# A change to a kernel

A Trainium2 kernel in raw Bass. Each change is traced through the code before it is run; then its result is given, and at the end why.

## The inputs

From the reference program:

~~~python
kernel_name = 'mk_flamingo_gated_d1_seqx_r4_f1c723'
~~~

The reference program's inputs, by name, type and shape:

~~~text
x: float32 [4, 512, 512]
ctx_1024: float32 [4, 512, 256]
g_xattn: float32 [1]
g_ffn: float32 [1]
L0_xattn_Wq: float32 [128, 256]
L0_xattn_bq: float32 [128]
L0_xattn_Wk: float32 [128, 256]
L0_xattn_bk: float32 [128]
L0_ffn_gate_w: float32 [64, 512]
L0_ffn_w_gate: float32 [64, 512, 352]
L0_ffn_w_up: float32 [64, 512, 352]
L0_ffn_w_down: float32 [64, 352, 512]
L0_ffn_sh_gate: float32 [704, 512]
L0_ffn_sh_up: float32 [704, 512]
L0_ffn_sh_down: float32 [512, 704]
~~~

## The kernel

This version passes the check below. Parts that the changes do not touch are left out, as marked.

~~~python
import concourse.bass as bass
from concourse import mybir
from contextlib import ExitStack
P = 128
B, L, H, C, D = 4, 512, 512, 256, 128
T = B * L
E, F, TOPK, CAP = 64, 352, 6, 128
NT = T // P
NTB = L // P
FSH = 2 * F
ROW = H + E
GU = 4 * F
WALL = 2 * GU + 3 * H
# ... lines 14 to 16 left out
FR = mybir.dt.float32r
I32 = mybir.dt.int32
ALU = mybir.AluOpType
# ... lines 20 to 25 stand in the diff
FOUND = -2.0e38
ABSENT = 3.0e38
FKS = [128, 128, F - 256]
EARLY = [0, 4, 8, 12, 13, 14]
LOOPED = 6
LISTS = 2
SLACK = 4
NXG = 4
UNITS = {"G": slice(0, GU), "U": slice(GU, 2 * GU), "D": slice(2 * GU, WALL)}
PIECES = {"G": [(P, 0, GU)], "U": [(P, GU, 2 * GU)],
          "D": [(P, 2 * GU, 2 * GU + 2 * H), (FKS[2], 2 * GU + 2 * H, WALL)]}
def plan_jobs():
    jobs = [("s", t, h) for t in EARLY for h in range(2)]
    lead = len(jobs)
    rest = [("s", t, h) for t in range(NT) if t not in EARLY for h in range(2)]
# ... lines 41 to 47 left out
class Plan:
    def __init__(self):
        self.jobs, self.lead = plan_jobs()
        jobs = self.jobs
        self.job_of = {j[1]: n for n, j in enumerate(jobs) if j[0] == "e"}
        self.srcs = [j for j in jobs[self.lead:] if j[2] == 0]
        self.src_no = [None if n < self.lead else self.srcs.index((j[0], j[1], 0)) for n, j in enumerate(jobs)]
        self.first_use = {s: self.src_no.index(s) for s in range(len(self.srcs))}
        self.last_use = {s: n for n, s in enumerate(self.src_no) if s is not None}
# ... lines 57 to 59 left out
        self.out_no, k = {}, 0
# ... lines 61 to 65 left out
        self.lists_at = self.lead - LISTS
        self._units()
        self._fetches()
    def place(self, n):
        kind, k, _ = self.jobs[n]
# ... lines 71 to 75 left out
    def _units(self):
        ahead = [(e, u) for e in range(E) for u in ("G", "U", "D")]
        ahead.sort(key=lambda k: (self.job_of[k[0]] - (0 if k[1] == "D" else 1), k[0]))
        self.unit_no = {k: i for i, k in enumerate(ahead)}
        self.low_no = {k: i for i, k in enumerate(k for k in ahead if k[1] == "D" and k[0] >= 2)}
        per_step = 3 * E / (len(self.jobs) - self.lead)
        done = 0
        self.todo = []
        for n in range(len(self.jobs) + 1):
            todo = []
            while ahead and n < len(self.jobs):
                e, u = ahead[0]
                must = n >= self.job_of[e] - (0 if u == "D" else 1)
                if e < 2:
                    may = n >= LOOPED if e == 0 else n > self.lists_at
                else:
                    may = self.job_of[e - 2] + (1 if u == "D" else 0) <= n - 1
                assert may or not must
                if not may or (not must and done >= per_step * (n - self.lead + SLACK)):
                    break
                todo.append(ahead.pop(0))
# ... lines 97 to 124 stand in the diff
        return s if s is not None and self.first_use[s] == n + 1 else None
    def wset(self, n):
        j = self.jobs[n]
        return j[2] if j[0] == "s" else 2 + j[1]
def build(nc, x, xtr, ctxt, gx, gf, wq, bq, wk, bk, gw, wg, wu, wd, sg, su, sd, cst, y, rows):
    ctx = ExitStack()
    plan = Plan()
    jobs, NJ = plan.jobs, len(plan.jobs)
    def sb(stack, name, shape, dt=FP):
        return stack.enter_context(nc.sbuf_tensor(name, shape, dt))
    def sem(name):
        return ctx.enter_context(nc.semaphore(name))
    ident = sb(ctx, "ident", [P, P])[:, :]
    SWH = [sb(ctx, f"SWH{s}", [P, WALL], FR) for s in range(2)]
    SWL = [sb(ctx, f"SWL{s}", [P, WALL], FR) for s in range(2)]
    with ExitStack() as split:
        RA = [sb(split, f"RA{s}", [P, WALL]) for s in range(2)]
    with ExitStack() as early:
        sb(early, "under", [P, WALL])
        xrh = sb(early, "xrh", [P, 512], FR)
        xrl = sb(early, "xrl", [P, 512], FR)
# ... lines 146 to 148 left out
        hEh = sb(early, "hEh", [P, 384], FR)
        hEl = sb(early, "hEl", [P, 384], FR)
# ... lines 151 to 156 stand in the diff
    actx = ExitStack()
    xs0 = sb(actx, "xs0", [P, NTB, H])
    cx1 = sb(actx, "cx1", [P, 2, L])
    wqs = sb(actx, "wqs", [P, 2, D])
    wks = sb(actx, "wks", [P, 2, D])
    QT = sb(actx, "QT", [P, L])
    KT = sb(actx, "KT", [P, L])
    At = sb(actx, "At", [P, NTB, L])
    lTh = sb(actx, "lTh", [P, 4, L], FR)
    lTl = sb(actx, "lTl", [P, 4, L], FR)
    ATh = sb(actx, "ATh", [P, 4, L], FR)
    ATl = sb(actx, "ATl", [P, 4, L], FR)
    xs = [xs0, sb(actx, "xs1", [P, NTB, H])]
    bqk = sb(actx, "bqk", [P, 2])
    gws = sb(actx, "gws", [P, 4, E])
    r2 = sb(actx, "r2", [P, RING, ROW])
    st = sb(actx, "st", [P, 2, NTB, 6])
    mv = sb(actx, "mv", [P, 2, NTB, 2])
    rs = sb(actx, "rs", [P, 3, 5, NTB])
    sm = sb(actx, "sm", [P, 3, NTB])
    cs = sb(actx, "cs", [P, 2 * P + E + 1 + NT])
    base, column = cs[:, P:P + E], cs[:, P + E:2 * P + E]
    spare, tok1 = cs[:, 2 * P + E:2 * P + E + 1], cs[:, 2 * P + E + 1:]
    tri = sb(actx, "tri", [P, P], BF)
    ones = sb(actx, "ones", [P, P], BF)
    v8 = sb(actx, "v8", [P, 2, 8])
    mr = sb(actx, "mr", [P, 2, E])
    rt = sb(actx, "rt", [P, 4, 4])
    mk = sb(actx, "mk", [P, 2, E], BF)
    run = sb(actx, "run", [P, 4, E], BF)
    key = sb(actx, "key", [P, 3, E])
    k8 = sb(actx, "k8", [P, 8])
    li = sb(actx, "li", [P, 2, E])
    acc_of = lambda tile: li[:, tile % 2, :]
    di = sb(actx, "di", [P, TOPK], I32)
# ... lines 192 to 199 stand in the diff
    WH, WL = [None, None], [None, None]
    XG = [sb(ctx, f"XG{i}", [P, ROW]) for i in range(NXG)]
    xTh = [sb(ctx, f"xTh{i}", [P, 512], FR) for i in range(3)]
    xTl = [sb(ctx, f"xTl{i}", [P, 512], FR) for i in range(3)]
    sgl = sb(ctx, "sgl0", [P, F])
    hg = sb(ctx, "hg0", [P, 384])
    hTh = sb(ctx, "hTh0", [P, 384], FR)
    hTl = sb(ctx, "hTl0", [P, 384], FR)
# ... lines 208 to 213 stand in the diff
    def raw_of(w):
        return RA[w] if w < 2 else RW[w % 2]
    def x_of(n):
        if n < LOOPED:
            return xrh, xrl
        return xTh[plan.place(n)], xTl[plan.place(n)]
    def x_of_tile(tile):
        if tile >= NT - NTB:
            return XG[tile - (NT - NTB)][:, 0:512]
# ... lines 223 to 227 left out
    def h_of(n):
        return (sge, hge, hEh, hEl) if n < LOOPED else (sgl, hg, hTh, hTl)
    def out_of(n):
        return obe if n < LOOPED else ob[plan.out_no[n] % 2]
    def banks_of(n):
        return (5, 3) if n < LOOPED else (2 + 2 * (n % 2), 3 + 2 * (n % 2))
    in_x = [sem(f"in_x{i}") for i in range(2)]
    in_ctx = [sem(f"in_ctx{i}") for i in range(2)]
    in_xt = sem("in_xt")
    in_w, in_cst, in_g, in_gw = (sem(f"in_{n}") for n in ("w", "cst", "g", "gw"))
    raw = {(u, i): sem(f"raw{u}{i}") for u in "GUD" for i in range(2)}
    out_z = sem("out_z")
    out_x = [sem(f"out_x{i}") for i in range(2)]
    out_row = [sem(f"out_row{i}") for i in range(RING)]
    xg = [sem(f"xg{i}") for i in range(NXG)]
    xh = [sem(f"xh{i}") for i in range(NXG)]
    acc = sem("acc")
# ... lines 245 to 252 stand in the diff
         "z", "c", "st1", "st2", "mv1", "mv2", "rs", "mx", "rc", "AT", "x2", "v8", "nm", "mr", "mk", "pk",
         "key", "k8", "di", "ci", "ex", "oc", "list", "rr", "ix", "sw", "wl", "xT", "hg", "hT", "pad", "gt"))
    pool_nh, pool_rs1, pool_rs2, pool_lT, pool_run, pool_sc, pool_wl = (
        sem(f"pool_{n}") for n in ("nh", "rs1", "rs2", "lT", "run", "sc", "wl"))
    lists = PS[7][:, 0:E]
    logits, places = PS[7][:, 2 * E:3 * E], PS[7][:, 3 * E:4 * E]
    def raw_in(w, u):
        return (32 if u == "D" else 16) * (w // 2 + 1)
# ... lines 261 to 265 left out
    low_pool_early = {(0, "G"): 1, (0, "D"): 2, (1, "D"): 3}
    def low_pool(w, u):
        return low_pool_early[w, u] if w < 2 else 4 + plan.low_no[w - 2, u]
    def wait_low(g, w, u):
        if (w, u) in low_dve_early:
            g.wait_ge(dve_sw, low_dve_early[w, u])
        elif w >= 2:
            g.wait_ge(dve_wl, low_dve(w, u))
        if w < 2 and (w, u) in low_pool_early or u == "D" and w > 3:
# ... lines 275 to 277 left out
    def wait_fetched(g, s):
        kind = plan.srcs[s][0]
        count = sum(plan.srcs[r][0] == kind for r in range(s % NXG, s + 1, NXG))
        g.wait_ge((xg if kind == "e" else xh)[s % NXG], 16 * count)
    def wait_x(g, tile):
# ... lines 283 to 288 stand in the diff
        g.wait_ge(pool_wl, 3)
    def over_early(g):
        g.wait_ge(pe_lg, NT - NTB)
        g.wait_ge(pe_dn, LOOPED)
        g.wait_ge(acc, 16 * (LOOPED // 2))
# ... lines 294 to 316 left out
    def sync(sp):
# ... lines 318 to 330 left out
        def load_raw(w, u):
# ... lines 332 to 347 left out
            else:
# ... lines 349 to 351 left out
                sp.dma_start(t[0:FKS[2], o + 2 * H:o + 3 * H], d_[256:F, :]).then_inc(s, 16)
        def store_x(b):
            sp.wait_ge(dve_x2, 4 * b + 4)
# ... lines 355 to 370 left out
        sp.dma_start(y[T:ROWS, :], r2[:, RING - 1, 0:H]).then_inc(out_z, 16)
# ... lines 372 to 403 left out
    def tensor(pe):
# ... lines 405 to 416 left out
        def energy(b, m):
            pe.wait_ge(act_qk, 2 * b + 2)
            if b:
                pe.wait_ge(act_ex, 4 * b + m)
            elif m >= 2:
                pe.wait_ge(act_ex, m - 1)
            bank = 2 if b or m % 2 == 0 else 4
            pe.matmul(PS[bank][:, :], QT[:, m * P:(m + 1) * P], KT[:, :], start=True, stop=True).then_inc(pe_en, 1)
        def transpose_at(b, m):
# ... lines 426 to 428 left out
            elif m == 0 and b >= 2:
                wait_x(pe, 4 * (b - 1) - 1)
            for c in range(4):
# ... lines 432 to 442 stand in the diff
            n = 0
            for c in range(4):
                for a, w in ((lTh, ATh), (lTh, ATl), (lTl, ATh)):
                    t = pe.matmul(PS[bank][:, :], a[:, c, i * P:(i + 1) * P], w[:, c, :], start=(n == 0), stop=(n == 11))
                    n += 1
            t.then_inc(pe_xm, 1)
        def route_transpose(b, i):
# ... lines 450 to 453 left out
            for c in range(4):
                t = pe.transpose(PS[0][:, c * P:(c + 1) * P], r2[:, tile % RING, c * P:(c + 1) * P], ident)
# ... lines 456 to 488 left out
        def x_transposes(s):
            wait_fetched(pe, s)
            pe.wait_ge(dve_xT, len(EARLY) + s)
            if s == 0:
                wait_x(pe, NT - 1)
            for c in range(4):
                t = pe.transpose(PS[0][:, c * P:(c + 1) * P], XG[s % NXG][:, c * P:(c + 1) * P], ident)
            t.then_inc(pe_tg, 1)
        def up(n):
            w = plan.wset(n)
            wh, wl = dest(w)
# ... lines 500 to 502 left out
                pe.wait_ge(dve_xT, plan.x_no(n))
            if n == 0 or n == 2:
# ... lines 505 to 511 stand in the diff
            elif n:
                pe.wait_ge(dve_hg, n - 1)
# ... lines 514 to 517 left out
            k = 0
            for c in range(4):
# ... lines 520 to 525 stand in the diff
        def h_transposes(n):
            hg_ = h_of(n)[1]
            pe.wait_ge(dve_hg, n + 1)
            if n == 0 or n == LOOPED:
                pe.wait_ge(dve_pad, 1 + n // LOOPED)
            for c in range(3):
                t = pe.transpose(PS[1][:, c * P:(c + 1) * P], hg_[:, c * P:(c + 1) * P], ident)
            t.then_inc(pe_th, 1)
        def down(n):
            w = plan.wset(n)
            wh, wl = dest(w)
            _, _, hh, hl = h_of(n)
            bank = plan.dbank[n]
            pe.wait_ge(dve_hT, n + 1)
            if w >= 2 or n < 2:
                wait_low(pe, w, "D")
            if plan.first[n]:
                before = [m for m in range(n) if plan.final[m] and plan.dbank[m] == bank]
                if before:
                    pe.wait_ge(act_ob, plan.out_no[before[-1]] + 1)
                elif bank == 7:
                    pe.wait_ge(dve_ix, 2)
            k = 0
            for c in range(3):
                m = FKS[c]
                o = 2 * GU + c * H
                for a, w_ in ((hh, wh), (hh, wl), (hl, wh)):
                    k += 1
                    t = pe.matmul(PS[bank][:, :], a[0:m, c * P:(c + 1) * P], w_[0:m, o:o + H],
                                  start=(k == 1 and plan.first[n]), stop=(k == 9 and plan.final[n]))
            t.then_inc(pe_dn, 1)
# ... lines 557 to 564 left out
        for m in range(NTB):
            transpose_at(0, m)
# ... lines 567 to 578 stand in the diff
                    enlist(b - 1, i - 2, 4 * (b - 1) + i)
                if i >= 1:
                    route_slots(b - 1, i - 1)
# ... lines 582 to 591 stand in the diff
                transpose_at(b + 1, 1)
                if b + 2 < B:
# ... lines 594 to 597 left out
                transpose_at(b + 1, 3)
            if b:
# ... lines 600 to 613 stand in the diff
                enlist(b - 1, 3, 4 * b + 1)
            elif i <= 4:
# ... lines 616 to 627 stand in the diff
        def lT_high(b, i):
            if i == 0:
# ... lines 630 to 633 left out
            act.activation(lTh[:, :, cols], xt[:, :, cols], ACT.Copy).then_inc(act_lT, 1)
        def project(b, k):
# ... lines 636 to 640 left out
            act.activation((QT, KT)[k][:, :], PS[(5, 3)[k]][:, :], ACT.Identity, bias=bqk[:, k:k + 1]).then_inc(act_qk, 1)
        def exponent(b, m):
# ... lines 643 to 646 left out
            bank = 2 if b or m % 2 == 0 else 4
            act.activation(At[:, m, :], PS[bank][:, :], ACT.Exp, bias=sm[:, 0, m:m + 1],
                           accum_out=sm[:, 1, m:m + 1]).then_inc(act_ex, 1)
        def normalise(b, m):
            act.wait_ge(dve_rc, 4 * b + m + 1)
            act.activation(At[:, m, :], At[:, m, :], ACT.Copy, scale=sm[:, 2, m:m + 1]).then_inc(act_at, 1)
        def at_high(b, m):
# ... lines 654 to 657 left out
            act.activation(ATh[:, :, m * P:(m + 1) * P], src, ACT.Copy).then_inc(act_AT, 1)
        def less_mean(b):
            xb = xs[b % 2]
            act.wait_ge(pool_rs1, 9 * (b + 1))
            for i in range(NTB):
                act.activation(xb[:, i, :], xb[:, i, :], ACT.Identity, bias=rs[:, b % 2, 4, i:i + 1]).then_inc(act_xc, 1)
        def layer2(b, tiles):
# ... lines 665 to 669 left out
            for i in tiles:
# ... lines 671 to 676 left out
                act.activation(r2[:, tile % RING, 0:H].rearrange("p (k m) -> p k m", k=4),
                               xs[b % 2][:, i, :].rearrange("p (m k) -> p k m", k=4), ACT.Identity,
                               bias=rs[:, 2, 4, i:i + 1], scale=rs[:, 2, 1, i:i + 1]).then_inc(act_n2, 1)
        def x_high(b, i):
# ... lines 681 to 689 left out
            act.activation(x_of_tile(tile), PS[0][:, :], ACT.Copy).then_inc(act_l2, 1)
            if tile in EARLY:
                if 0 < tile < NT - NTB:
                    act.wait_ge(pe_gu, tile // 2)
                act.activation(split_of_tile(tile)[0][:, :], PS[0][:, :], ACT.Copy).then_inc(act_xT, 1)
        def route_copy(b, i):
# ... lines 696 to 699 left out
            act.activation(r2[:, tile % RING, H:ROW], logits, ACT.Copy).then_inc(act_lg, 1)
        def number(b, i):
# ... lines 702 to 707 left out
            act.activation(oe[:, :, :], ex[:, :, :], ACT.Copy, scale=tok1[:, tile:tile + 1]).then_inc(act_oe, 1)
        def score(b, i):
            tile = 4 * b + i
            sc = r2[:, tile % RING, H:ROW]
            act.wait_ge(dve_mr, tile + 1)
            act.wait_ge(dve_nm, 2 * tile + 2)
            act.activation(sc, sc, ACT.Exp, bias=rt[:, i, 0:1], accum_out=rt[:, i, 1:2]).then_inc(act_sc, 1)
        def split_high(w, u):
            h, _ = dest(w)
            act.wait_ge(raw[u, w % 2], raw_in(w, u))
            if w == 2:
                over_first(act)
            elif w == 3:
                over_second(act)
            for np_, a, b_ in PIECES[u]:
                t = act.activation(h[0:np_, a:b_], raw_of(w)[0:np_, a:b_], ACT.Copy)
            t.then_inc(act_wh, 1)
        def fetch(s):
            if plan.srcs[s][0] == "e":
# ... lines 727 to 737 stand in the diff
            wait_row(act, k)
# ... lines 739 to 744 stand in the diff
            if n:
                act.wait_ge(dve_hg, n)
            g = PS[banks_of(n)[0]][:, 0:F]
            if n < plan.lead:
                act.activation(h_of(n)[0][:, :], g, ACT.Tanh, scale=0.5).then_inc(act_si, 1)
            else:
                act.activation(h_of(n)[0][:, :], g, ACT.Silu).then_inc(act_si, 1)
        def h_high(n):
            act.wait_ge(pe_th, n + 1)
            act.activation(h_of(n)[2][:, :], PS[1][:, 0:384], ACT.Copy).then_inc(act_hT, 1)
        def scale_out(n):
            if not plan.final[n]:
                return
            i = plan.out_no[n]
            act.wait_ge(pe_dn, n + 1)
            if i and n < LOOPED:
                act.wait_ge(acc, 16 * i)
            elif n >= LOOPED + 4:
# ... lines 763 to 769 stand in the diff
        act.dma_start(tg2[:, 0:1], gx.to_broadcast([P, 1])).then_inc(in_g, 16)
        act.dma_start(tg2[:, 1:2], gf.to_broadcast([P, 1])).then_inc(in_g, 16)
# ... lines 772 to 791 left out
        split_high(0, "G")
        split_high(0, "U")
        for i in range(NTB):
# ... lines 795 to 798 left out
            split_high(*((0, "D"), (1, "G"), (1, "U"), (1, "D"))[i])
        normalise(1, 3)
        for b in range(B):
# ... lines 802 to 818 stand in the diff
                    if n:
                        number((n - 1) // 4, (n - 1) % 4)
                    if b + 1 < B:
# ... lines 822 to 828 stand in the diff
                at_high(b + 1, 1)
                if b + 2 < B:
# ... lines 831 to 834 left out
                at_high(b + 1, 3)
                layer2(b, (0,))
# ... lines 837 to 858 stand in the diff
            if i < 3:
# ... lines 860 to 879 stand in the diff
            t.then_inc((dve_st1, dve_st2)[w], 1)
        def aggregate(w, b):
# ... lines 882 to 892 left out
        def stats2_last():
# ... lines 894 to 897 left out
            dve.tensor_scalar(ve, mv[:, 1, :, 1], EPS, None, ALU.add).then_inc(dve_rs, 1)
# ... lines 899 to 902 left out
            dve.tensor_scalar(r.bitcast(I32), t.bitcast(I32), -1.0, float(0x5F3759DF), ALU.mult,
                              ALU.add).then_inc(dve_rs, 1)
# ... lines 905 to 914 left out
            dve.scalar_tensor_tensor(out=rs[:, 2, 4, :], in0=mv[:, 1, :, 0], scalar=-1.0, in1=r, op0=ALU.mult,
                                     op1=ALU.mult).then_inc(dve_rs, 1)
        def maximum(b, m):
            dve.wait_ge(pe_en, 4 * b + m + 1)
            bank = 2 if b or m % 2 == 0 else 4
            dve.tensor_reduce(sm[:, 0, m:m + 1], PS[bank][:, :], AX.X, ALU.max, negate=True).then_inc(dve_mx, 1)
        def inverse(b, m):
            dve.wait_ge(act_ex, 4 * b + m + 1)
            dve.reciprocal(sm[:, 2, m:m + 1], sm[:, 1, m:m + 1]).then_inc(dve_rc, 1)
        def at_low(b, m):
            dve.wait_ge(act_AT, 4 * b + m + 1)
            src = PS[m % 2][:, :].rearrange("p (c m) -> p c m", c=4)
            dve.tensor_tensor(ATl[:, :, m * P:(m + 1) * P], src, f32(ATh[:, :, m * P:(m + 1) * P]),
                              ALU.subtract).then_inc(dve_AT, 1)
        def residual(b, i):
# ... lines 930 to 937 stand in the diff
            if b:
                dve.wait_ge(dve_mv2, b)
            bn(1, b, i)
        def route_top(b, i):
            tile = 4 * b + i
            j = tile % 2
            sc = r2[:, tile % RING, H:ROW]
# ... lines 945 to 949 left out
            dve.max(v8[:, j, :], sc).then_inc(dve_v8, 1)
            dve.wait_ge(dve_v8, tile + 1)
            dve.tensor_scalar(rt[:, i, 0:1], v8[:, j, 0:1], -1.0, None, ALU.mult).then_inc(dve_nm, 1)
            dve.memset(v8[:, j, TOPK:8], ABSENT).then_inc(dve_nm, 1)
        def route_mark(b, i):
# ... lines 955 to 959 left out
            dve.match_replace(mr[:, j, :], v8[:, j, :], r2[:, tile % RING, H:ROW], FOUND).then_inc(dve_mr, 1)
# ... lines 961 to 965 left out
        def route_slots(b, i):
# ... lines 967 to 976 left out
            dve.tensor_tensor(key[:, 1, :], base, ps, ALU.subtract).then_inc(dve_key, 1)
            dve.wait_ge(dve_pk, 2 * tile + 1)
            dve.wait_ge(dve_key, tile + 1)
            dve.tensor_tensor(key[:, 2, :], key[:, 0, :], key[:, 1, :], ALU.mult).then_inc(dve_pk, 1)
            dve.wait_ge(dve_pk, 2 * tile + 2)
            dve.max(k8[:, :], key[:, 2, :]).then_inc(dve_k8, 1)
        def route_hot(b, i):
            tile = 4 * b + i
            dve.wait_ge(dve_k8, tile + 1)
            dve.tensor_scalar(di[:, :], k8[:, 0:TOPK], -1.0, float(NOSLOT), ALU.mult, ALU.add).then_inc(dve_di, 1)
            if tile:
                dve.wait_ge(act_oe, tile)
            dve.tensor_tensor(ex[:, :, :], key[:, 2, :].unsqueeze(1).to_broadcast([P, TOPK, E]),
                              k8[:, 0:TOPK].unsqueeze(2).to_broadcast([P, TOPK, E]), ALU.is_equal).then_inc(dve_ex, 1)
# ... lines 991 to 997 left out
            dve.tensor_tensor(oc[:, :, :], column.unsqueeze(1).to_broadcast([P, TOPK, P]),
                              ci[:, :].unsqueeze(2).to_broadcast([P, TOPK, P]), ALU.is_equal).then_inc(dve_oc, 1)
        def make_lists():
            dve.wait_ge(dve_list, NT)
            dve.tensor_scalar(key[:, 0, :], acc_of(NT - 1), 0.5, spare, ALU.is_lt, ALU.mult).then_inc(dve_ix, 1)
            dve.wait_ge(dve_ix, 1)
            dve.scalar_tensor_tensor(out=idx[:, :], in0=acc_of(NT - 1), scalar=-1.0, in1=key[:, 0, :], op0=ALU.add,
                                     op1=ALU.add).then_inc(dve_ix, 1)
        def add_list(b, i):
# ... lines 1007 to 1011 left out
            if tile:
                dve.wait_ge(dve_list, tile)
                dve.tensor_tensor(acc_of(tile), acc_of(tile - 1), lists, ALU.add).then_inc(dve_list, 1)
            else:
                dve.tensor_copy(acc_of(tile), lists).then_inc(dve_list, 1)
# ... lines 1017 to 1022 left out
        def split_low(w, u):
            h, l = dest(w)
            dve.wait_ge(act_wh, high_no(w, u))
            if w == 2:
                over_first(dve)
            elif w == 3:
                over_second(dve)
            for np_, a, b_ in PIECES[u] if w <= 3 else PIECES[u][:1]:
                t = dve.tensor_tensor(l[0:np_, a:b_], raw_of(w)[0:np_, a:b_], f32(h[0:np_, a:b_]), ALU.subtract)
            t.then_inc(dve_sw if w < 2 else dve_wl, 1)
        def x_low(b, i):
# ... lines 1034 to 1037 left out
            dve.wait_ge(act_xT, EARLY.index(tile) + 1)
            dve.tensor_tensor(l[:, :], PS[0][:, :], f32(h[:, :]), ALU.subtract).then_inc(dve_xT, 1)
        def source_low(s):
            h, l = x_of(plan.first_use[s])
            dve.wait_ge(act_xT, len(EARLY) + s + 1)
            dve.tensor_tensor(l[:, :], PS[0][:, :], f32(h[:, :]), ALU.subtract).then_inc(dve_xT, 1)
        def gate(n):
            s_, hg_, _, _ = h_of(n)
            bg, bu = banks_of(n)
            dve.wait_ge(act_si, n + 1)
            if n < plan.lead:
                dve.scalar_tensor_tensor(out=s_[:, :], in0=s_[:, :], scalar=1.0, in1=PS[bg][:, 0:F], op0=ALU.add,
                                         op1=ALU.mult).then_inc(dve_gt, 1)
                dve.wait_ge(dve_gt, n + 1)
                dve.scalar_tensor_tensor(out=hg_[:, 0:F], in0=s_[:, :], scalar=0.5, in1=PS[bu][:, 0:F], op0=ALU.mult,
                                         op1=ALU.mult).then_inc(dve_hg, 1)
            else:
                dve.tensor_tensor(hg_[:, 0:F], PS[bu][:, 0:F], s_[:, :], ALU.mult).then_inc(dve_hg, 1)
        def h_low(n):
            _, _, hh, hl = h_of(n)
            dve.wait_ge(act_hT, n + 1)
            dve.tensor_tensor(hl[:, :], PS[1][:, 0:384], f32(hh[:, :]), ALU.subtract).then_inc(dve_hT, 1)
# ... lines 1060 to 1078 left out
        for i in range(NTB):
            residual(0, i)
            maximum(1, i)
            stats2(0, i)
            if i:
                split_low(*((0, "U"), (1, "G"), (1, "U"))[i - 1])
            inverse(1, i)
        for b in range(B):
            if b == 1:
                over_raw(dve)
                dve.memset(hge[:, F:384], 0.0).then_inc(dve_pad, 1)
# ... lines 1090 to 1100 stand in the diff
                        route_slots((n - 1) // 4, (n - 1) % 4)
# ... lines 1102 to 1108 stand in the diff
                        route_hot((n - 1) // 4, (n - 1) % 4)
                    if b + 1 < B:
                        inverse(b + 1, i)
                    if b + 1 < B and i >= 2:
                        stats1(b + 1, (2 * i - 4, 2 * i - 3))
                    if n:
# ... lines 1115 to 1121 stand in the diff
                    dve.wait_ge(pool_rs2, 8 * b)
                aggregate(1, b)
                for m in range(NTB):
                    at_low(b + 1, m)
# ... lines 1126 to 1132 stand in the diff
        route_hot(b - 1, 3)
        inverse_sum(b - 1, 3)
        route_top(b, 0)
# ... lines 1136 to 1146 stand in the diff
            if i < 3:
                x_low(b, i + 1)
            if i == 0:
                add_list(b - 1, 3)
            elif i <= 4:
# ... lines 1152 to 1158 stand in the diff
                route_hot(b, i)
                inverse_sum(b, i)
# ... lines 1161 to 1167 stand in the diff
            ve, r, t = (rs[:, b % 2, k, :] for k in range(3))
            at = 9 * b
            pool.wait_ge(dve_mv1, b + 1)
            if b >= 2:
                pool.wait_ge(dve_x2, 4 * (b - 1))
            else:
                pool.wait_ge(pool_nh, 3)
            pool.tensor_scalar(ve, mv[:, 0, :, 1], EPS, None, ALU.add).then_inc(pool_rs1, 1)
            pool.wait_ge(pool_rs1, at + 1)
            pool.tensor_tensor(r, ve, rs[:, b % 2, 3, :], ALU.pow).then_inc(pool_rs1, 1)
            pool.wait_ge(pool_rs1, at + 2)
            pool.tensor_tensor(t, r, r, ALU.mult).then_inc(pool_rs1, 1)
            pool.wait_ge(pool_rs1, at + 3)
            pool.tensor_tensor(t, t, ve, ALU.mult).then_inc(pool_rs1, 1)
            pool.wait_ge(pool_rs1, at + 4)
            pool.tensor_scalar(t, t, -0.5, 1.5, ALU.mult, ALU.add).then_inc(pool_rs1, 1)
            pool.wait_ge(pool_rs1, at + 5)
            pool.tensor_tensor(r, r, t, ALU.mult).then_inc(pool_rs1, 1)
            pool.wait_ge(pool_rs1, at + 6)
            pool.wait_ge(act_tg, 1)
            pool.tensor_scalar(r, r, tgx, None, ALU.mult).then_inc(pool_rs1, 1)
            pool.wait_ge(pool_rs1, at + 7)
            pool.tensor_tensor(t, mv[:, 0, :, 0], r, ALU.mult).then_inc(pool_rs1, 1)
            pool.wait_ge(pool_rs1, at + 8)
            pool.tensor_scalar(rs[:, b % 2, 4, :], t, -1.0, None, ALU.mult).then_inc(pool_rs1, 1)
        def rstd2(b):
            ve, r, t = (rs[:, 2, k, :] for k in range(3))
            at = 8 * b
# ... lines 1196 to 1200 left out
            pool.tensor_scalar(ve, mv[:, 1, :, 1], EPS, None, ALU.add).then_inc(pool_rs2, 1)
            pool.wait_ge(pool_rs2, at + 1)
            pool.tensor_tensor(r, ve, rs[:, 2, 3, :], ALU.pow).then_inc(pool_rs2, 1)
            pool.wait_ge(pool_rs2, at + 2)
            pool.tensor_tensor(t, r, r, ALU.mult).then_inc(pool_rs2, 1)
            pool.wait_ge(pool_rs2, at + 3)
            pool.tensor_tensor(t, t, ve, ALU.mult).then_inc(pool_rs2, 1)
            pool.wait_ge(pool_rs2, at + 4)
            pool.tensor_scalar(t, t, -0.5, 1.5, ALU.mult, ALU.add).then_inc(pool_rs2, 1)
            pool.wait_ge(pool_rs2, at + 5)
            pool.tensor_tensor(r, r, t, ALU.mult).then_inc(pool_rs2, 1)
            pool.wait_ge(pool_rs2, at + 6)
            pool.tensor_tensor(t, mv[:, 1, :, 0], r, ALU.mult).then_inc(pool_rs2, 1)
            pool.wait_ge(pool_rs2, at + 7)
            pool.tensor_scalar(rs[:, 2, 4, :], t, -1.0, None, ALU.mult).then_inc(pool_rs2, 1)
        def count(b, i):
# ... lines 1217 to 1224 left out
            pool.tensor_tensor(run[:, (tile + 1) % 4, :], run[:, tile % 4, :], mk[:, tile % 2, :],
                               ALU.add).then_inc(pool_run, 1)
        def scale_score(b, i):
            tile = 4 * b + i
            sc = r2[:, tile % RING, H:ROW]
            pool.wait_ge(dve_rr, tile + 1)
            pool.tensor_scalar(sc, sc, rt[:, i, 2:3], tgf, ALU.mult, ALU.mult).then_inc(pool_sc, 1)
# ... lines 1232 to 1235 left out
        def split_low(w, u):
            h, l = dest(w)
            pool.wait_ge(act_wh, high_no(w, u))
            for np_, a, b_ in PIECES[u] if w < 2 else PIECES[u][1:]:
                t = pool.tensor_tensor(l[0:np_, a:b_], raw_of(w)[0:np_, a:b_], f32(h[0:np_, a:b_]), ALU.subtract)
            t.then_inc(pool_wl, 1)
        def fetch(s):
# ... lines 1243 to 1253 stand in the diff
                pool.wait_ge(dve_ix, 2)
                for i in range(RING):
                    wait_row(pool, NT - 1 - i)
            pool.indirect_dma_start(out=XG[s % NXG][:, :], out_offset=None, in_=rows[:, :],
                                    in_offset=bass.IndirectOffsetOnAxis(ap=idx[:, e:e + 1], axis=0)
                                    ).then_inc(xg[s % NXG], 16)
        def accumulate(n):
            if not plan.final[n]:
                return
            i, k = plan.out_no[n], jobs[n][1]
            pool.wait_ge(act_ob, i + 1)
            if i:
                pool.wait_ge(acc, 16 * i)
            if jobs[n][0] == "s":
                bb = k // NTB
                pool.wait_ge(out_x[bb % 2], 16 * (bb // 2 + 1))
                pool.dma_start(y[k * P:(k + 1) * P, :], out_of(n)[:, :], accum_op=ALU.add).then_inc(acc, 16)
            else:
                if k == 0:
                    pool.wait_ge(out_x[0], 32)
                    pool.wait_ge(out_x[1], 32)
                    pool.wait_ge(out_z, 32)
                pool.indirect_dma_start(out=y[:, :], out_offset=bass.IndirectOffsetOnAxis(ap=idx[:, k:k + 1], axis=0),
                                        in_=out_of(n)[:, :], in_offset=None, compute_op=ALU.add).then_inc(acc, 16)
        for w in range(3):
            pool.memset(rs[:, w, 3, :], -0.5).then_inc(pool_nh, 1)
# ... lines 1280 to 1283 left out
        split_low(0, "G")
        for i in range(NTB):
            if i:
                lT_low(1, i - 1)
            if i == 1:
                split_low(0, "D")
        for b in range(B):
            if b:
                for i in range(NTB):
                    n = 4 * (b - 1) + i
                    if i and b + 1 < B:
                        lT_low(b + 1, i - 1)
# ... lines 1296 to 1303 stand in the diff
                lT_low(b + 1, 3)
                rstd2(b)
            if b == 0:
                split_low(1, "D")
        b = B - 1
# ... lines 1309 to 1332 stand in the diff
    with nc.Block() as block:
        @block.sync
        def _(g):
            sync(g)
        @block.scalar
        def _(g):
            scalar(g)
        @block.tensor
        def _(g):
            tensor(g)
        @block.vector
        def _(g):
            vector(g)
        @block.gpsimd
        def _(g):
# ... lines 1348 to 1380 left out
~~~

## The check

Each version is built for the chip and then run in the instruction-level simulator with its race detector on. The run must end, and the outputs must be finite and agree with the reference within bounds. A version can fail by a data race, a semaphore race, a deadlock, NaN or inf, wrong values, a read of memory that it has not written, or a refusal by the build. The simulator fills memory that was never written with NaN and refuses most reads of bytes that still belong to an earlier tile.

## Change 1, to the kernel above

~~~diff
--- before.py
+++ after.py
@@ -20,6 +20,7 @@
 ACT = mybir.ActivationFunctionType
 AX = mybir.AxisListType
 BF = mybir.dt.bfloat16
+HF = mybir.dt.float16
 SLOTS = E * CAP
 NOSLOT = 2 * SLOTS
 RING = 6
@@ -97,28 +98,18 @@
                 done += 1
             self.todo.append(todo)
     def _fetches(self):
-        got, scaled, turned = 0, set(), set()
+        got, turned = 0, set()
         self.fetch = []
-        def more(n):
-            nonlocal got
+        for n in range(len(self.jobs) + 1):
+            if self.turns(n) is not None:
+                turned.add(self.turns(n))
             out = []
-            while got < len(self.srcs) and self.first_use[got] <= n + 3:
-                if n < self.lists_at:
-                    break
-                old = got - NXG
-                if old >= 0 and (self.last_use[old] not in scaled if self.srcs[old][0] == "e" else old not in turned):
+            while n >= self.lists_at and got < len(self.srcs) and self.first_use[got] <= n + 4:
+                if got >= NXG and got - NXG not in turned:
                     break
                 out.append(got)
                 got += 1
-            return out
-        for n in range(len(self.jobs) + 1):
-            a = []
-            if self.turns(n) is not None:
-                a = more(n)
-                turned.add(self.turns(n))
-            if n >= 1:
-                scaled.add(n - 1)
-            self.fetch.append((a, more(n)))
+            self.fetch.append(out)
         assert got == len(self.srcs)
     def turns(self, n):
         s = self.src_no[n + 1] if self.lead <= n + 1 < len(self.jobs) else None
@@ -151,6 +142,7 @@
         obe = sb(early, "obe", [P, H])
     RW = [sb(ctx, f"RW{s}", [P, WALL]) for s in range(2)]
     idx = sb(ctx, "idx", [P, E], I32)
+    wc = sb(ctx, "wc", [P, NXG])
     tg2 = sb(ctx, "tg2", [P, 4])
     tgx, tgf = tg2[:, 2:3], tg2[:, 3:4]
     PS = [ctx.enter_context(nc.psum_tensor(f"PS{i}", [P, 512], FP)) for i in range(8)]
@@ -192,8 +184,8 @@
     ci = sb(actx, "ci", [P, TOPK], I32)
     with ExitStack() as first:
         cxs = [sb(first, "cx0", [P, 2, L]), cx1]
-    oc = sb(actx, "oc", [P, TOPK, P], FR)
-    oe = sb(actx, "oe", [P, TOPK, E], FR)
+    oc = sb(actx, "oc", [P, TOPK, P], HF)
+    oe = sb(actx, "oe", [P, TOPK, E], HF)
     ex = sb(actx, "ex", [P, TOPK, E], BF)
     xt = sb(actx, "xt", [P, 4, L])
     actx.close()
@@ -208,6 +200,10 @@
     ob = [sb(ctx, f"ob{i}", [P, H]) for i in range(2)]
     for i in range(2):
         WH[i], WL[i] = sb(ctx, f"WH{i}", [P, WALL], FR), sb(ctx, f"WL{i}", [P, WALL], FR)
+    def mixed(b, i):
+        return (i,) if b < B - 1 else ((0, 1), (2,), (3,), ())[i]
+    def mix_bank(b, i):
+        return 4 if i % 2 == 0 or 0 < b < B - 1 else 6 if b == 0 else 2
     f32 = lambda ap: ap.bitcast(FP)
     def dest(w):
         return (SWH[w], SWL[w]) if w < 2 else (WH[w % 2], WL[w % 2])
@@ -245,8 +241,8 @@
     pe_pj, pe_en, pe_ta, pe_xm, pe_t2, pe_lg, pe_ps, pe_li, pe_tg, pe_gu, pe_th, pe_dn = (
         sem(f"pe_{n}") for n in ("pj", "en", "ta", "xm", "t2", "lg", "ps", "li", "tg", "gu", "th", "dn"))
     (act_tg, act_lT, act_qk, act_ex, act_at, act_AT, act_xc, act_n2, act_l2, act_lg, act_oe, act_sc, act_wh, act_xT, act_si,
-     act_hT, act_ob) = (sem(f"act_{n}") for n in ("tg", "lT", "qk", "ex", "at", "AT", "xc", "n2", "l2", "lg", "oe", "sc",
-                                                  "wh", "xT", "si", "hT", "ob"))
+     act_hT, act_wc, act_ob) = (sem(f"act_{n}") for n in ("tg", "lT", "qk", "ex", "at", "AT", "xc", "n2", "l2", "lg", "oe", "sc",
+                                                  "wh", "xT", "si", "hT", "wc", "ob"))
     (dve_z, dve_c, dve_st1, dve_st2, dve_mv1, dve_mv2, dve_rs, dve_mx, dve_rc, dve_AT, dve_x2, dve_v8, dve_nm,
      dve_mr, dve_mk, dve_pk, dve_key, dve_k8, dve_di, dve_ci, dve_ex, dve_oc, dve_list, dve_rr, dve_ix, dve_sw, dve_wl, dve_xT, dve_hg, dve_hT,
      dve_pad, dve_gt) = (sem(f"dve_{n}") for n in (
@@ -283,6 +279,9 @@
         g.wait_ge(act_l2, tile + 1)
         if tile in EARLY:
             g.wait_ge(dve_xT, EARLY.index(tile) + 1)
+    def wait_turned(g, s):
+        g.wait_ge(pe_tg, s + 1)
+        g.wait_ge(act_xT, len(EARLY) + s + 1)
     def over_raw(g):
         g.wait_ge(act_wh, 6)
         g.wait_ge(dve_sw, 3)
@@ -432,11 +431,15 @@
                 t = pe.transpose(PS[m % 2][:, c * P:(c + 1) * P], At[:, m, c * P:(c + 1) * P], ident)
             t.then_inc(pe_ta, 1)
         def mix(b, i):
-            bank = 4 if b or i % 2 == 0 else 6
+            bank = mix_bank(b, i)
             if i == 0:
                 pe.wait_ge(dve_AT, 4 * b + 4)
             pe.wait_ge(pool_lT, 4 * b + i + 1)
-            if b:
+            if b == B - 1 and i == 1:
+                pe.wait_ge(act_ex, 4 * B)
+            elif b == B - 1 and i:
+                pe.wait_ge(dve_x2, 4 * b + i - 1)
+            elif b:
                 pe.wait_ge(dve_x2, 4 * b + i)
             elif i >= 2:
                 pe.wait_ge(dve_x2, i - 1)
@@ -505,7 +508,6 @@
                 pe.wait_ge(act_qk, 6 + n)
             if n == LOOPED:
                 pe.wait_ge(act_ex, 4 * B)
-            elif n == LOOPED + 1:
                 pe.wait_ge(dve_x2, 4 * B)
             if 0 < n <= LOOPED:
                 pe.wait_ge(dve_hg, n)
@@ -520,6 +522,10 @@
                 for a, w_ in ((h, wh), (h, wl), (l, wh)):
                     for bank, o in ((bg, 0), (bu, GU)):
                         k += 1
+                        if k == 9 and n > LOOPED:
+                            h_transposes(n - 1)
+                        if k == 17 and n >= plan.lead and plan.turns(n) is not None:
+                            x_transposes(plan.turns(n))
                         t = pe.matmul(PS[bank][:, 0:F], a[:, c * P:(c + 1) * P], w_[:, o + c * F:o + (c + 1) * F],
                                       start=(k <= 2), stop=(k > 22))
             t.then_inc(pe_gu, 1)
@@ -567,12 +573,13 @@
         for b in range(B):
             for i in range(NTB):
                 n = 4 * (b - 1) + i
-                mix(b, i)
+                for j in mixed(b, i):
+                    mix(b, j)
                 if b == 0:
                     energy(1, i)
                     continue
-                if n and i % 2 == 0:
-                    h_transposes(n // 2 - 1)
+                if i % 2:
+                    h_transposes(n // 2)
                 if b >= 2 and i == 1:
                     enlist(b - 2, 3, 4 * (b - 1) + 1)
                 if i >= 2:
@@ -582,10 +589,10 @@
                 route_transpose(b - 1, i)
                 if b + 1 < B:
                     energy(b + 1, i)
-                if n and i % 2 == 0:
-                    down(n // 2 - 1)
+                if i % 2:
+                    down(n // 2)
                 route_logits(b - 1, i)
-                if i % 2:
+                if i % 2 == 0:
                     up(n // 2)
             if b + 1 < B:
                 transpose_at(b + 1, 0)
@@ -600,14 +607,14 @@
                 enlist(b - 1, 2, 4 * b)
                 route_slots(b - 1, 3)
         b = B - 1
-        h_transposes(LOOPED - 1)
         route_transpose(b, 0)
-        down(LOOPED - 1)
         route_logits(b, 0)
         for n in range(LOOPED, NJ + 1):
             i = n - LOOPED
             if n < NJ:
                 up(n)
+            else:
+                h_transposes(n - 1)
             if i < 3:
                 route_transpose(b, i + 1)
             if i == 0:
@@ -616,12 +623,10 @@
                 enlist(b, i - 1, min(4 * b + 1 + i, NT))
             if i < 4:
                 route_slots(b, i)
-            if plan.turns(n) is not None:
+            if n == plan.lead - 1:
                 x_transposes(plan.turns(n))
             if n > LOOPED:
                 down(n - 1)
-            if n < NJ:
-                h_transposes(n)
             if i < 3:
                 route_logits(b, i + 1)
     def scalar(act):
@@ -727,11 +732,7 @@
                 return
             k = plan.srcs[s][1]
             if s >= NXG:
-                old = s - NXG
-                if plan.srcs[old][0] == "e":
-                    act.wait_ge(act_ob, plan.out_no[plan.last_use[old]] + 1)
-                else:
-                    act.wait_ge(pe_tg, old + 1)
+                wait_turned(act, s - NXG)
             else:
                 over_small(act)
                 over_x(act)
@@ -739,6 +740,9 @@
             act.dma_start(XG[s % NXG][:, :], rows[k * P:(k + 1) * P, :]).then_inc(xh[s % NXG], 16)
         def source_high(s):
             act.wait_ge(pe_tg, s + 1)
+            kind, k, _ = plan.srcs[s]
+            if kind == "e":
+                act.activation(wc[:, s % NXG:s % NXG + 1], XG[s % NXG][:, H + k:H + k + 1], ACT.Copy).then_inc(act_wc, 1)
             act.activation(x_of(plan.first_use[s])[0][:, :], PS[0][:, :], ACT.Copy).then_inc(act_xT, 1)
         def silu(n):
             act.wait_ge(pe_gu, n + 1)
@@ -763,7 +767,8 @@
                 act.wait_ge(acc, 16 * (i - 1))
             wcol = tgf
             if jobs[n][0] == "e":
-                wcol = XG[plan.src_no[n] % NXG][:, H + jobs[n][1]:H + jobs[n][1] + 1]
+                wcol = wc[:, plan.src_no[n] % NXG:plan.src_no[n] % NXG + 1]
+                act.wait_ge(act_wc, jobs[n][1] + 1)
             act.activation(out_of(n)[:, :], PS[plan.dbank[n]][:, :], ACT.Copy, scale=wcol).then_inc(act_ob, 1)
         act.dma_start(ident, cst[:, 0:P]).then_inc(in_cst, 16)
         act.dma_start(cs[:, :], cst[:, P:]).then_inc(in_cst, 16)
@@ -802,17 +807,17 @@
             if b:
                 for i in range(NTB):
                     n = 4 * (b - 1) + i
-                    if i == 2:
-                        silu(n // 2 - 1)
+                    if i % 2:
+                        silu(n // 2)
                     if i and b + 1 < B:
                         lT_high(b + 1, i - 1)
-                    if n and i % 2 == 0:
-                        h_high(n // 2 - 1)
+                    if i % 2:
+                        h_high(n // 2)
                     x_high(b - 1, i)
                     if b + 1 < B:
                         exponent(b + 1, i)
-                    if n and i % 2 == 0:
-                        scale_out(n // 2 - 1)
+                    if i % 2:
+                        scale_out(n // 2)
                     if n:
                         score((n - 1) // 4, (n - 1) % 4)
                     route_copy(b - 1, i)
@@ -822,7 +827,6 @@
                         normalise(b + 1, i)
                     if i < 2:
                         layer2(b - 1, (i + 2,))
-                silu(n // 2)
             if b + 1 < B:
                 lT_high(b + 1, 3)
                 at_high(b + 1, 0)
@@ -837,22 +841,26 @@
                 less_mean(b + 1)
                 layer2(b, (1,))
         b = B - 1
-        h_high(LOOPED - 1)
         layer2(b, (0,))
         x_high(b, 0)
         layer2(b, (1,))
-        scale_out(LOOPED - 1)
         score(b - 1, 3)
         route_copy(b, 0)
         number(b - 1, 3)
         layer2(b, (2, 3))
         for n in range(LOOPED, NJ + 1):
             todo = plan.todo[n]
-            half = (len(todo) * 2 + 2) // 3
             i = n - LOOPED
             if i:
                 h_high(n - 1)
-            for e, u in todo[:half]:
+            for e, u in todo[:1]:
+                split_high(2 + e, u)
+            if n >= plan.lead and plan.turns(n) is not None:
+                source_high(plan.turns(n))
+            if n >= plan.lead:
+                for s in plan.fetch[n]:
+                    fetch(s)
+            for e, u in todo[1:2]:
                 split_high(2 + e, u)
             if n < NJ:
                 silu(n)
@@ -860,20 +868,19 @@
                 x_high(b, i + 1)
             if i < 4:
                 score(b, i)
-            for s in plan.fetch[n][0]:
-                fetch(s)
-            if plan.turns(n) is not None:
+            if n == plan.lead - 1:
                 source_high(plan.turns(n))
+            if n < plan.lead:
+                for s in plan.fetch[n]:
+                    fetch(s)
             if i < 3:
                 route_copy(b, i + 1)
             if i < 4:
                 number(b, i)
-            for e, u in todo[half:]:
+            for e, u in todo[2:]:
                 split_high(2 + e, u)
             if i:
                 scale_out(n - 1)
-            for s in plan.fetch[n][1]:
-                fetch(s)
     def vector(dve):
         def bn(w, b, i):
             t = dve.bn_stats(st[:, w, i, :], xs[b % 2][:, i, :])
@@ -930,8 +937,7 @@
             xb = xs[b % 2]
             dve.wait_ge(pe_xm, 4 * b + i + 1)
             dve.wait_ge(act_xc, 4 * b + i + 1)
-            bank = 4 if b or i % 2 == 0 else 6
-            dve.scalar_tensor_tensor(out=xb[:, i, :], in0=PS[bank][:, :], scalar=rs[:, b % 2, 1, i:i + 1], in1=xb[:, i, :],
+            dve.scalar_tensor_tensor(out=xb[:, i, :], in0=PS[mix_bank(b, i)][:, :], scalar=rs[:, b % 2, 1, i:i + 1], in1=xb[:, i, :],
                                      op0=ALU.mult, op1=ALU.add).then_inc(dve_x2, 1)
         def stats2(b, i):
             dve.wait_ge(dve_x2, 4 * b + i + 1)
@@ -1090,11 +1096,12 @@
             if b:
                 for i in range(NTB):
                     n = 4 * (b - 1) + i
-                    if i == 2:
-                        gate(n // 2 - 1)
-                    residual(b, i)
-                    if n and i % 2 == 0:
-                        h_low(n // 2 - 1)
+                    if i % 2:
+                        gate(n // 2)
+                    for j in mixed(b, i):
+                        residual(b, j)
+                    if i % 2:
+                        h_low(n // 2)
                     if n >= 2:
                         add_list((n - 2) // 4, (n - 2) % 4)
                     if n:
@@ -1102,7 +1109,8 @@
                     x_low(b - 1, i)
                     if b + 1 < B:
                         maximum(b + 1, i)
-                    stats2(b, i)
+                    for j in mixed(b, i):
+                        stats2(b, j)
                     if b == B - 1 and i == 3:
                         stats2_last()
                     if n:
@@ -1115,7 +1123,6 @@
                         inverse_sum((n - 1) // 4, (n - 1) % 4)
                     route_top(b - 1, i)
                     route_mark(b - 1, i)
-                gate(n // 2)
             if b + 1 < B:
                 if b:
                     aggregate(0, b + 1)
@@ -1126,7 +1133,6 @@
         b = B - 1
         over_small(dve)
         dve.memset(hg[:, F:384], 0.0).then_inc(dve_pad, 1)
-        h_low(LOOPED - 1)
         add_list(b - 1, 2)
         route_slots(b - 1, 3)
         x_low(b, 0)
@@ -1136,11 +1142,14 @@
         route_mark(b, 0)
         for n in range(LOOPED, NJ + 1):
             todo = plan.todo[n]
-            half = (len(todo) * 2 + 2) // 3
             i = n - LOOPED
             if i:
                 h_low(n - 1)
-            for e, u in todo[:half]:
+            for e, u in todo[:1]:
+                split_low(2 + e, u)
+            if n >= plan.lead and plan.turns(n) is not None:
+                source_low(plan.turns(n))
+            for e, u in todo[1:2]:
                 split_low(2 + e, u)
             if n < NJ:
                 gate(n)
@@ -1152,7 +1161,7 @@
                 add_list(b, i - 1)
             if i == 4:
                 make_lists()
-            if plan.turns(n) is not None:
+            if n == plan.lead - 1:
                 source_low(plan.turns(n))
             if i < 4:
                 route_slots(b, i)
@@ -1161,7 +1170,7 @@
             if i < 3:
                 route_top(b, i + 1)
                 route_mark(b, i + 1)
-            for e, u in todo[half:]:
+            for e, u in todo[2:]:
                 split_low(2 + e, u)
     def gpsimd(pool):
         def rstd1(b):
@@ -1243,11 +1252,8 @@
             if plan.srcs[s][0] != "e":
                 return
             e = plan.srcs[s][1]
-            old = s - NXG
-            if old >= 0 and plan.srcs[old][0] == "e":
-                pool.wait_ge(act_ob, plan.out_no[plan.last_use[old]] + 1)
-            elif old >= 0:
-                pool.wait_ge(pe_tg, old + 1)
+            if s >= NXG:
+                wait_turned(pool, s - NXG)
             if e == 0:
                 over_small(pool)
                 over_x(pool)
@@ -1296,8 +1302,8 @@
                     if n:
                         count((n - 1) // 4, (n - 1) % 4)
                         scale_score((n - 1) // 4, (n - 1) % 4)
-                    if n >= 5 and i % 2:
-                        accumulate((n - 3) // 2)
+                    if n >= 4 and i % 2 == 0:
+                        accumulate(n // 2 - 1)
             if b + 1 < B:
                 if b:
                     rstd1(b + 1)
@@ -1309,24 +1315,17 @@
         count(b - 1, 3)
         scale_score(b - 1, 3)
         for n in range(LOOPED, NJ + 1):
-            todo = plan.todo[n]
-            half = (len(todo) * 2 + 2) // 3
             i = n - LOOPED
             if i == 0:
                 accumulate(n - 1)
             if i < 4:
                 count(b, i)
                 scale_score(b, i)
-            for e, u in todo[:half]:
+            for s in plan.fetch[n]:
+                fetch(s)
+            for e, u in plan.todo[n]:
                 if u == "D" and e >= 2:
                     split_low(2 + e, u)
-            for s in plan.fetch[n][0]:
-                fetch(s)
-            for e, u in todo[half:]:
-                if u == "D" and e >= 2:
-                    split_low(2 + e, u)
-            for s in plan.fetch[n][1]:
-                fetch(s)
             if i:
                 accumulate(n - 1)
         pool.wait_ge(acc, 16 * plan.outs)
~~~

### Trace

1. The hunks in order.
 - `HF` names float16.
 - `_fetches` looks ahead `n + 4` and frees an XG slot once it is turned.
 - New `wc` [P, 4] in `ctx`.
 - `oc` and `oe` go from FR to HF, ahead of `ex` and `xt` in `actx`.
 - `mixed`/`mix_bank` give batch 3 two mixes at i=0, on banks 4 and 2.
 - Semaphore `act_wc` and helper `wait_turned`.
 - PE: `mix` waits; `up(6)` takes the `dve_x2` wait; `h_transposes`/`x_transposes` move inside `up`; looped up/down swap parity.
 - ACT: fetch waits, the `wc` copy, tail order.
 - DVE and Pool follow the same order.

2. Fetch plan. `lists_at` is 12 - 2 = 10. At n=10 sources with first use up to 14 are fetched; source 0 turns at n=11. In a run of experts, source s+4 is first used at f+4 and so is fetched at n=f, while s turned at n=f-1. On ACT `source_high(plan.turns(n))` precedes `fetch(s)`, so the self-wait in `wait_turned` is met.

3. `wc`. Does the column copy finish before XG is overwritten? The copy is issued before the activation that increments `act_xT`, and the Trainium skill's TensorE page calls the ScalarE queue strict FIFO; `wait_turned` waits on that increment. `scale_out` waits `act_wc` at `jobs[n][1] + 1`, which matches the k-th copy if experts run in index order; the order is in left-out lines. Slot reuse: expert f-4 is scaled at iteration f-3, ahead of `silu(f-2)`, and `source_high` for f runs at f-1 behind `pe_tg`, which PE raises after waiting for `gate(f-2)`, itself behind that `silu`. All operands are fp32 in SBUF, legal for ACT.

4. Mix of batch 3. `mix(3,0)` uses bank 4 after `dve_x2` 12. `mix(3,1)` uses bank 2 after `act_ex` 16, which is `exponent(3,3)`, the last reader of the energy there. `mix(3,2)` waits for 13, so residual(3,0) has freed bank 4. `mix(3,3)` waits for 14, so residual(3,1) has freed bank 2. `up(6)` on (2,3) waits for 16, and `up(7)` on (4,5) follows on the same queue. DVE at i=0 needs both mixes, and PE issues both first.

5. Looped jobs. `up(0)` at b=1, i=0; `gate(0)`, `h_transposes(0)`, `down(0)` at i=1; `up(1)` at i=2; `down(1)` at i=3. `x_high` of tile 4 waits `pe_gu` 2, met by `up(1)`; tile 8 waits 4, met by `up(3)` at b=2, i=2. PS[1] is reused by `transpose_at(2, 1)` after `down(1)` waited `dve_hT` 2. `accumulate(1)` sits at n=4, `accumulate(3)` at n=8, `accumulate(5)` at tail i=0; `scale_out(5)` waits acc 32, reachable.

6. Tail inside `up`. k runs 1 to 24; `h_transposes(n-1)` enters at k=9, in bank 1, and `x_transposes` at 17, in bank 0, so the open groups of the gate banks keep their bits. `gate(n)` overwrites `hg` only after `pe_gu` n+1, whose last matmul follows those transposes. `h_high(n-1)` overwrites `hTh` after `pe_th` n, issued after `down(n-2)`. n=96 takes the `else`. ACT and DVE share the order todo[:1], source, todo[1:2], gate, so no cycle forms. `x_of` slot choice is in left-out lines; the one written was likely last read by `up(n-1)` or earlier, which PE issues before `x_transposes`.

7. fp16 values. `oc` holds 0 or 1; `oe` holds token numbers, which are exact in fp16 if they stay at or below 2048. With T = 2048 they would.

8. fp16 addresses. `cx0` is taken in a nested stack, `with ExitStack() as first:`, and released at once, then `oc`, `oe`, `ex`, `xt` are taken. The same idiom elsewhere (`sb(early, "under", [P, WALL])` as a spacer over the released RA region) shows that a released region is handed out again from its start. `cx0` is [P, 2, 512] fp32: 4096 bytes per partition.
 - Before: oc 6·128·4 = 3072, oe 6·64·4 = 1536, ex 6·64·2 = 768, total 5376. `xt` began at 5376, clear of cx0.
 - After: oc 1536, oe 768, ex 768, total 3072. `xt` begins at 3072, inside cx0's 4096.

 So the last 1024 bytes of cx0, `cxs[0][:, 1, 256:512]`, are now the first 1024 of `xt`, `xt[:, 0, 0:256]`.

9. Are the two live together? `cxs` alternates by batch with `in_ctx[0]`, so cx0 would hold context of batches 0 and 2. `xt` is one buffer for every batch, read by `act.activation(lTh[:, :, cols], xt[:, :, cols], ACT.Copy)`. `lT_high(b + 1, 3)` for b=0 puts batch 1's `xt` in use throughout b=0, and `if b + 2 < B:` at the end of b=0 is where batch 2's projection belongs, so batch 2's context has to land in cx0 in that same span. At the start both cx0 and `xt` are filled for batch 0. The sharing that the layout was built for was cx0 against oc/oe, which are first written in b=1, after that projection.

10. Does a wait close it? The diff touches neither the context loads, nor the `xt` loads, nor `project`, nor `lT_high`. Those lines are left out, but in the earlier layout xt and cx0 were disjoint, so no ordering between them was needed, and none is added. By the DMA page of the Trainium skill, two DMAs are not ordered by their queue; only a completion wait orders them. A load of one buffer against the other's load, or against PE's or ACT's reads, therefore has nothing printed to order it.

11. Weighing. The riskiest-looking PE and ACT moves hold. The shrunken `oc`/`oe` drop `xt` onto 1024 bytes of a live `cx0`. That would show first as unordered accesses to the same SBUF bytes near the start; wrong values would follow if it were not caught. The remaining doubt is whether left-out waits happen to order the loads. A data race is the forecast.

Verdict before the run: it fails with a data race (chance of passing: 14 in 100).

### Result

The version failed with a data race.

~~~text
RaceCondition: Single-core race (core 0)
WRITE(xt) without proper synchronization with prior op WRITE(cx0) that updates in_ctx0 to 16, but this WRITE only waited on in_ctx0 >= 0. Both are SDMA packets (numbered per (queue, engine) ring, over the whole run, in the order their producers registered them): prior is packets on HWDGE queue of SP (qSPDynamicHW) engines 0,1,2,3,4,5,6,7,8,9,10,11,12,13,14,15 (#0 on engine 0); current is packets on HWDGE queue of SP (qSPDynamicHW) engines 0,1,2,3,4,5,6,7,8,9,10,11,12,13,14,15 (#5 on engine 0): same ring (engine 0), but no packet from #0 up to (not including) #5 carries DMB or WB, and a bit on  [cut]
Prior Instruction I-52 :  SP DMACopy out=[dt.float32@cx0_set:[[1024, 128], [512, 2], [1, 512]]] in=[dt.float32@i_ctxt_set:[[512, 128], [65536, 2], [1, 512]]] queue=qSPDynamicHW mode=Copy oob_is_err=True cce_op=AluOpType.bypass single_packet=False ant_dge_precooked=True  update:S[in_ctx0]+=16
Current Instruction I-57 :  SP DMACopy out=[dt.float32@xt_set:[[2048, 128], [512, 4], [1, 512]]] in=[dt.float32@i_xtr_set:[[512, 128], [65536, 4], [1, 512]]] queue=qSPDynamicHW mode=Copy oob_is_err=True cce_op=AluOpType.bypass single_packet=False ant_dge_precooked=True  update:S[in_xt]+=16
~~~

## Trying a fix

Step 8 found this fault. The message's I-52 fills `cx0` and I-57 fills `xt`, whose first 1024 bytes now lie in it, with `in_ctx0 >= 0` as the only wait. The repair must restore the 2304 bytes per partition that the `HF` tensors gave up.

~~~diff
--- before.py
+++ after.py
@@ -187,4 +187,5 @@
     oc = sb(actx, "oc", [P, TOPK, P], HF)
     oe = sb(actx, "oe", [P, TOPK, E], HF)
+    sb(actx, "gap", [P, 576])
     ex = sb(actx, "ex", [P, TOPK, E], BF)
     xt = sb(actx, "xt", [P, 4, L])
~~~

`oc` and `oe` now take 1536 + 768 bytes; the gap of 576 fp32 adds 2304, so `ex` begins at 4608 and `xt` at 5376 again, both past the 4096 bytes of `cx0`. The `actx` total equals the earlier one, and only `wc` adds to the space. What remains is a second fault behind this early race, perhaps in the moved fetch, `wc` or `mix` waits; the trace's steps on those hold, so a pass is more likely. Chance of passing: 77 in 100.

The patched version passed the check.

The run confirms that the gap cures the fault: `xt` and `cx0` share no bytes, though the patched version was not run on a chip. The first cause's "must restore the 2304 bytes" is too strong. For `xt`, 1024 would do, as `sb(actx, "gap", [P, 256])` before `xt` (not run). "as the only wait" also overreads: `in_ctx0 >= 0` is no wait and concerns that semaphore alone. The gap gives up the space that fp16 saved.

## Why change 1 failed

The rule is in the code's layout and the message: `cx0` is released at once, so only the sizes of the tensors laid over it hold `xt` clear. With FR they came to 5376 bytes against 4096, and no wait was needed.

A chip could be harmed as well: the Trainium skill's DMA page says that two DMAs through one engine and queue are not ordered in their writes, so the shared bytes can end with either load's data (not run).

The trace in hindsight. The forecast was right. Step 8 decided it with its sums, step 9 placed the clash at the start, where both buffers are filled for batch 0, and step 10 applied the right rule for this pair, that a queue does not order the writes of two DMAs.

One clause of step 9 says too much: `lT_high(b + 1, 3)` opens ACT's printed work for b=0 and is its last read of batch 1's `xt`, so it does not show that `xt` is in use throughout b=0. Steps 9 and 10 rested on left-out lines for the loads and their waits; the message settles that no wait orders this first pair, which closes the doubt in step 11. Step 3's expert order and step 6's x slots also rested on left-out lines; the patched version keeps those changes and passes the check.

To carry over. When a change shrinks tensors that serve as filler over a released region, as by a narrower dtype, add up the bytes again. Check that the next tensor still starts past the end of the one that lay there, or that waits order every use of the bytes the two share, with what one holds read for the last time before the other is written.
